# A change to a kernel

A Trainium2 kernel in Tile for eight cores. Each change is traced through the code before it is run; then its result is given, and at the end why.

## The inputs

From the reference program:

~~~python
kernel_name = 'mk_sandwich_d1_jaxref_r4_9863d5'
~~~

The reference program's inputs, by name, type and shape, before any split over the cores:

~~~text
L0_attn_hidden_states: bfloat16 [2, 2048, 1024]
L0_attn_w_qkv: bfloat16 [1536, 1024]
L0_attn_b_qkv: bfloat16 [1536]
L0_attn_w_dense: bfloat16 [1024, 1024]
L0_attn_b_dense: bfloat16 [1024]
L0_ffn_W_base: bfloat16 [1024, 1024]
L0_ffn_b_base: bfloat16 [1024]
L0_ffn_W_router: bfloat16 [8, 1024]
L0_ffn_A: bfloat16 [8, 16, 1024]
L0_ffn_B: bfloat16 [8, 1024, 16]
~~~

## The kernel

This version passes the check below. Parts that the changes do not touch are left out, as marked.

~~~python
import numpy as np
import ml_dtypes
from concourse import mybir
import concourse.bass as bass
from concourse.masks import make_identity
ACT = mybir.ActivationFunctionType
ALU = mybir.AluOpType
F32 = mybir.dt.float32
BF = mybir.dt.bfloat16
# ... lines 10 to 15 stand in the diff
        "L0_attn_w_qkv": (None, ALL8),
        "L0_attn_w_dense": (None, ("core_a", "core_b")),
        "L0_ffn_W_base": (None, ALL8),
# ... lines 19 to 22 left out
def _rope_table():
    inv = (1.0 / 1000000.0 ** (np.arange(0, 32, 2, dtype=np.float32) / 32)).astype(np.float32)
    d = np.arange(128) % 32
    tab = np.zeros((4, 128, 2, 512), np.float32)
    for c in range(4):
        tok = ((4 * np.arange(8)[:, None] + c) * 64 + np.arange(64)[None, :]).reshape(-1).astype(np.float32)
        ang = (tok[None, :] * inv[d % 16][:, None]).astype(np.float32)
# ... lines 30 to 40 stand in the diff
    w_qkv, b_qkv = ins["L0_attn_w_qkv"], ins["L0_attn_b_qkv"]
    w_dense, b_dense = ins["L0_attn_w_dense"], ins["L0_attn_b_dense"]
    W_base, b_base = ins["L0_ffn_W_base"], ins["L0_ffn_b_base"]
    W_router, A_in, B_in = ins["L0_ffn_W_router"], ins["L0_ffn_A"], ins["L0_ffn_B"]
# ... lines 45 to 57 stand in the diff
        tc.tile_pool(name="const", bufs=1) as cst,
        tc.tile_pool(name="wts", bufs=1) as wts,
        tc.tile_pool(name="work", bufs=2) as wk,
        tc.tile_pool(name="pp", bufs=6) as ppool,
        tc.tile_pool(name="small", bufs=6) as sm,
        tc.tile_pool(name="psS", bufs=2, space=bass.MemoryType.PSUM) as psS,
        tc.tile_pool(name="psV", bufs=2, space=bass.MemoryType.PSUM) as psV,
        tc.tile_pool(name="psO", bufs=2, space=bass.MemoryType.PSUM) as psO,
    ):
        WKV = wts.tile([128, 8, 512], BF, name="WKV")
        WQ = wts.tile([128, 8, 1024], BF, name="WQ")
        WD = wts.tile([128, 8, 1024], BF, name="WD")
# ... lines 70 to 176 stand in the diff
                nc.gpsimd.tensor_scalar(out=ve[:], in0=mv[:, 1:2], scalar1=EPS, scalar2=None, op0=ALU.add)
                nc.gpsimd.tensor_tensor(out=r[:], in0=ve[:], in1=mhalf[:], op=ALU.pow)
                return r
            def normed(dst, src):
                st = sm.tile([128, 2, 6], F32, tag="st", name="st")
                mv = sm.tile([128, 2], F32, tag="mv", name="mv")
                for i in range(2):
                    nc.vector.bn_stats(out=st[:, i, :], in_=src[:, i * 512 : i * 512 + 512])
                nc.vector.bn_aggr(out=mv[:], in_=st[:].rearrange("p a b -> p (a b)"))
                r = rstd_of(mv)
                nc.vector.tensor_scalar(
                    out=dst, in0=src, scalar1=mv[:, 0:1], scalar2=r[:], op0=ALU.subtract, op1=ALU.mult
                )
# ... lines 190 to 196 stand in the diff
                qb = wk.tile([128, 512], BF, tag="qb", name="qb")
                nc.vector.tensor_tensor(
                    out=qb[:, :n].rearrange("p (b t) -> p b t", b=nblk),
                    in0=ps.rearrange("p (b t) -> p b t", b=nblk),
                    in1=bias_cols.unsqueeze(2).broadcast_to([128, nblk, 128]),
# ... lines 202 to 208 stand in the diff
                sin = rope[:, 1, t * 128 : t * 128 + 128].unsqueeze(1).broadcast_to([128, nblk, 128])
                v3 = lambda a: a[:, :n].rearrange("p (b t) -> p b t", b=nblk)
                nc.vector.tensor_tensor(out=v3(t1), in0=v3(qb), in1=cos, op=ALU.mult)
                nc.vector.tensor_tensor(out=v3(t2), in0=rot.rearrange("p (b t) -> p b t", b=nblk), in1=sin, op=ALU.mult)
                nc.vector.tensor_tensor(
                    out=dst3,
                    in0=t1[:, :n].rearrange("p (b j q) -> p b j q", b=nblk, j=2),
# ... lines 216 to 230 stand in the diff
                            kps[:, h * 128 : h * 128 + 128],
                            lhsT=WKV[:, k, h * 128 : h * 128 + 128],
                            rhs=xT[:, k, :],
# ... lines 234 to 245 stand in the diff
                kdst = KGv[:, :, 1 + 2 * t : 3 + 2 * t, :].rearrange("p r b f -> p r (b f)")
# ... lines 247 to 310 stand in the diff
                    qps = psO.tile([128, 512], F32, tag="o", name="po")
                    for blk in range(4):
                        for k in range(8):
                            nc.tensor.matmul(
                                qps[:, blk * 128 : blk * 128 + 128],
                                lhsT=WQ[:, k, (h * 4 + blk) * 128 : (h * 4 + blk) * 128 + 128],
                                rhs=xnT[t][:, k, :],
                                start=(k == 0),
                                stop=(k == 7),
                            )
                    rope_apply(
# ... lines 322 to 335 stand in the diff
                    if j == 5 or j == 7:
                        tiles.append("x")
                    if j == 6:
# ... lines 339 to 371 stand in the diff
                                in_=P[0:64, :],
                                pattern=[[0, 16], [1, 64]],
                                compare_op=ALU.is_ge,
                                fill=0.0,
                                base=0,
                                channel_multiplier=-1,
# ... lines 378 to 383 stand in the diff
                            plan.append((P[:], Vd[tl[0]][:, tl[1], :], tl))
                    plan = plan[1:] + plan[:1]
                    for n, (P, V, tl) in enumerate(plan):
                        for h in range(2):
                            for bk in range(2):
                                kv = 4 * h + 2 * u + bk
                                for p in range(2):
                                    c0 = bk * 512 + h * 256 + p * 128
                                    nc.tensor.matmul(
                                        acc[:, h * 4 + bk * 2 + p, :],
                                        lhsT=P[:, c0 : c0 + 128],
                                        rhs=V[:, kv * 33 : kv * 33 + 33],
                                        start=(n == 0 and h == 0 and bk == 0 and p == 0),
# ... lines 397 to 414 stand in the diff
                    ps = psum_o(F32, 512)
                    for k in range(8):
                        nc.tensor.matmul(
                            ps, lhsT=ctxT[t][:, k, :], rhs=WD[:, k, n * 512 : n * 512 + 512], start=(k == 0), stop=(k == 7)
                        )
                    nc.vector.tensor_tensor(
                        out=y[:, n * 512 : n * 512 + 512], in0=ps, in1=bd_b[:, n * 512 : n * 512 + 512], op=ALU.add
                    )
                yn = wk.tile([128, 1024], BF, tag="yn", name="yn")
                normed(yn[:], y[:])
                x1 = wk.tile([128, 1024], BF, tag="x1", name="x1")
                nc.vector.tensor_tensor(out=x1[:], in0=yn[:], in1=xt[:, t, :], op=ALU.add)
                xn = wk.tile([128, 1024], BF, tag="xn", name="xn")
                normed(xn[:], x1[:])
                xT = wk.tile([128, 8, 128], BF, tag="x1T", name="x1T")
                transposed(xT[:], xn[:])
                hp = psum_o(F32, 512)
                for k in range(8):
                    nc.tensor.matmul(hp[:, 0:136], lhsT=xT[:, k, :], rhs=WF[:, k, 1024:1160], start=(k == 0), stop=(k == 7))
                lg = sm.tile([128, 8], F32, tag="lg", name="lg")
                nc.vector.tensor_copy(out=lg[:], in_=hp[:, 128:136])
                mx = sm.tile([128, 8], F32, tag="mx", name="mx")
                ix = sm.tile([128, 8], mybir.dt.uint32, tag="ix", name="ix")
                nc.vector.max_with_indices(mx[:], ix[:], lg[:])
                ixf = sm.tile([128, 2], F32, tag="ixf", name="ixf")
                nc.vector.tensor_copy(out=ixf[:], in_=ix[:, 0:2])
                df = sm.tile([128, 1], F32, tag="df", name="df")
                nc.vector.tensor_tensor(out=df[:], in0=mx[:, 1:2], in1=mx[:, 0:1], op=ALU.subtract)
                ee = sm.tile([128, 1], F32, tag="ee", name="ee")
                nc.scalar.activation(out=ee[:], in_=df[:], func=ACT.Exp)
                ep = sm.tile([128, 1], F32, tag="ep", name="ep")
                nc.vector.tensor_scalar(out=ep[:], in0=ee[:], scalar1=1.0, scalar2=0.5, op0=ALU.add, op1=ALU.mult)
                ww = sm.tile([128, 2], F32, tag="ww", name="ww")
                nc.vector.reciprocal(out=ww[:, 0:1], in_=ep[:])
                nc.vector.tensor_tensor(out=ww[:, 1:2], in0=ww[:, 0:1], in1=ee[:], op=ALU.mult)
                g1 = sm.tile([128, 8], F32, tag="g1", name="g1")
                g2 = sm.tile([128, 8], F32, tag="g2", name="g2")
                nc.vector.tensor_scalar(
                    out=g1[:], in0=iota8[:], scalar1=ixf[:, 0:1], scalar2=ww[:, 0:1], op0=ALU.is_equal, op1=ALU.mult
                )
                nc.vector.tensor_scalar(
                    out=g2[:], in0=iota8[:], scalar1=ixf[:, 1:2], scalar2=ww[:, 1:2], op0=ALU.is_equal, op1=ALU.mult
                )
                nc.vector.tensor_tensor(out=g1[:], in0=g1[:], in1=g2[:], op=ALU.add)
                hw = sm.tile([128, 128], BF, tag="hw", name="hw")
                nc.vector.tensor_tensor(
                    out=hw[:].rearrange("p (e r) -> p e r", e=8),
                    in0=hp[:, 0:128].rearrange("p (e r) -> p e r", e=8),
                    in1=g1[:].unsqueeze(2).broadcast_to([128, 8, 16]),
# ... lines 464 to 470 stand in the diff
                for n in range(2):
                    ps = psum_o(F32, 512)
                    for k in range(8):
                        nc.tensor.matmul(
                            ps, lhsT=xT[:, k, :], rhs=WF[:, k, n * 512 : n * 512 + 512], start=(k == 0), stop=False
                        )
                    nc.tensor.matmul(ps, lhsT=hwT[:], rhs=WF[:, 4 * n : 4 * n + 4, 1160:1288], start=False, stop=True)
                    nc.vector.tensor_tensor(
                        out=y2[:, n * 512 : n * 512 + 512], in0=ps, in1=bb_b[:, n * 512 : n * 512 + 512], op=ALU.add
                    )
                yn = wk.tile([128, 1024], BF, tag="yn", name="yn")
# ... lines 482 to 507 stand in the diff
~~~

## The check

Each version is built for the chip and then run in the instruction-level simulator with its race detector on. The run must end, and the outputs must be finite and agree with the reference within bounds. A version can fail by a data race, a semaphore race, a deadlock, NaN or inf, wrong values, a read of memory that it has not written, or a refusal by the build. The simulator fills memory that was never written with NaN and refuses most reads of bytes that still belong to an earlier tile. Tile gives a tile its slot at its first write; tiles of one tag take their slots in the order in which the code first writes them, while other ready work may be reordered; a deadlock over slots is found when the kernel is built.

## Change 1, to the kernel above

~~~diff
--- before.py
+++ after.py
@@ -10,6 +10,7 @@
 ALL8 = ("core_a", "core_b", "hbm")
 EPS = 1e-5
 SM_SCALE = 1.0 / 32.0
+SAFE_LO, SAFE_HI = 1e-25, 1e25
 def input_shard_spec():
     return {
         "L0_attn_hidden_states": ("core_a", None, None),
@@ -30,11 +31,19 @@
         tab[c, :, 0] = np.cos(ang)
         tab[c, :, 1] = np.where(d < 16, -1.0, 1.0)[:, None] * np.sin(ang)
     return tab.astype(ml_dtypes.bfloat16)
-def _perm():
-    p = np.zeros((128, 128), np.float32)
+def _consts():
+    t = np.zeros((128, 320), np.float32)
     for k in range(128):
-        p[k, k ^ 16] = 1.0
-    return p.astype(ml_dtypes.bfloat16)
+        t[k, k] = 1.0
+        t[k, 128 + (k ^ 16)] = 1.0
+        t[k, 256 + k % 64 + 1 : 320] = -1e30
+    return t.astype(ml_dtypes.bfloat16)
+def _select():
+    t = np.zeros((16, 8, 128), np.float32)
+    for g in range(8):
+        t[g, g] = 1.0
+        t[8 + g, g] = 1.0
+    return t.astype(ml_dtypes.bfloat16)
 def kernel(tc, ins, outs):
     nc = tc.nc
     x_in = ins["L0_attn_hidden_states"]
@@ -45,13 +54,14 @@
     out = outs[0]
     G = [list(range(8))]
     pid_sp = nc.sync.partition_id()
-    pid_pool = nc.gpsimd.partition_id()
+    pid_dv = nc.vector.partition_id()
     rope_dram = nc.inline_tensor(_rope_table(), name="rope_tab")
-    perm_dram = nc.inline_tensor(_perm(), name="perm_tab")
+    const_dram = nc.inline_tensor(_consts(), name="const_tab")
+    sel_dram = nc.inline_tensor(_select(), name="sel_tab")
     c_sp = nc.sync.snap(pid_sp % 4)
-    c_pl = nc.gpsimd.snap(pid_pool % 4)
+    c_dv = nc.vector.snap(pid_dv % 4)
     b4_sp = nc.sync.snap(pid_sp // 4 * 4)
-    b4_pl = nc.gpsimd.snap(pid_pool // 4 * 4)
+    b4_dv = nc.vector.snap(pid_dv // 4 * 4)
     VG = nc.dram_tensor("vgather", [8, 9, 64, 264], BF)
     OB = [nc.dram_tensor("ogather%d" % t, [8, 128, 1024], BF) for t in range(4)]
     with (
@@ -70,107 +80,88 @@
         WF = wts.tile([128, 8, 1288], BF, name="WF")
         KG = wts.tile([128, 72, 2, 64], BF, name="KG")
         KGv = KG[:].rearrange("p (r b) h k -> p r b (h k)", r=8)
-        shared = [WKV[:], WQ[:], WD[:], WF[:], KG[:], VG[:]] + [o[:] for o in OB]
-        with tc.collective(replica_groups=G, shared_outs=shared, sems=16) as cc:
+        FL = wts.tile([128, 8, 16], BF, name="FL")
+        shared = [WKV[:], WQ[:], WD[:], WF[:], KG[:], FL[:], VG[:]] + [o[:] for o in OB]
+        with tc.collective(replica_groups=G, shared_outs=shared, sems=18) as cc:
             sems = list(cc.sems)
             def bcast(dst, src, pattern, acq):
                 s = sems.pop(0)
                 inc = cc.remote_dma_broadcast_einops(dst, src, remote_sem=s, repeat=pattern)
                 cc.wait_inc(s, inc, acquire=[acq])
-            xt = wts.tile([128, 4, 1024], BF, name="xt")
-            xv = x_in[0].rearrange("(j c i) f -> c j i f", c=4, i=64)
-            def load_x():
-                for t in range(4):
-                    for jj in range(2):
-                        nc.sync.dma_start(
-                            out=xt[jj * 64 : jj * 64 + 64, t, :],
-                            in_=xv[bass.ds(c_sp, 1), 2 * t + jj].rearrange("c i f -> (c i) f"),
-                        )
-            w_nat = wts.tile([128, 2, 6, 128], BF, name="w_nat")
-            wv = w_qkv[:, :].rearrange("(h k s d) f -> k d h s f", h=2, k=4, s=6, d=32)
-            for s0, s1 in ((4, 6), (0, 4)):
-                if s0 == 0:
-                    load_x()
-                for k in range(4):
-                    for h in range(2):
-                        nc.sync.dma_start(out=w_nat[32 * k : 32 * k + 32, h, s0:s1, :], in_=wv[k, :, h, s0:s1])
-            rope = cst.tile([128, 2, 512], BF, name="rope")
-            nc.sync.dma_start(
-                out=rope[:], in_=rope_dram[bass.ds(c_sp, 1)].rearrange("c p s t -> (c p) s t")
-            )
-            perm = cst.tile([128, 128], BF, name="perm")
-            nc.sync.dma_start(out=perm[:], in_=perm_dram[:, :])
-            brow = cst.tile([10, 128], BF, name="brow")
+            ctab = cst.tile([128, 320], BF, name="ctab")
+            ident, perm, cmask = ctab[:, 0:128], ctab[:, 128:256], ctab[:, 256:320]
+            w_nat = wts.tile([96, 16, 128], BF, name="w_nat")
+            wv = w_qkv[:, :].rearrange("(k e p) f -> p e k f", k=8, e=2)
+            wnv = w_nat[:].rearrange("p (k e) f -> p e k f", e=2)
+            nc.scalar.dma_start(out=wnv[:, 1], in_=wv[:, 1])
+            nc.scalar.dma_start(out=ctab[:], in_=const_dram[:, :])
+            nc.scalar.dma_start(out=wnv[:, 0], in_=wv[:, 0])
+            brow = cst.tile([12, 128], BF, name="brow")
             bview = b_qkv[:].rearrange("(h k s d) -> h s k d", h=2, k=4, s=6, d=32)
             for h in range(2):
-                for blk in range(4):
-                    jh = (blk % 2) * 2 + blk // 2
-                    nc.sync.dma_start(
-                        out=brow[h * 4 + blk : h * 4 + blk + 1, :].rearrange("o (k d) -> o k d", k=4),
-                        in_=bview[h : h + 1, jh],
-                    )
-                nc.sync.dma_start(
-                    out=brow[8 + h : 9 + h, :].rearrange("o (k d) -> o k d", k=4), in_=bview[h : h + 1, 4]
+                nc.scalar.dma_start(
+                    out=brow[h * 6 : h * 6 + 6, :].rearrange("o (k d) -> o k d", k=4), in_=bview[h]
                 )
             bv = cst.tile([1, 256], BF, name="bv")
-            nc.sync.dma_start(
+            nc.scalar.dma_start(
                 out=bv[:].rearrange("o (k d) -> o k d", k=8),
                 in_=b_qkv[:].rearrange("(o k s d) -> o s k d", o=1, k=8, s=6)[:, 5],
             )
-            wd_nat = wts.tile([128, 8, 2, 64], BF, name="wd_nat")
-            h2_sp = nc.sync.snap(pid_sp % 2)
-            wdv = w_dense[:, :].rearrange("(n p) (k h d) -> h p n k d", p=128, k=2, h=2)
-            for k in range(2):
-                nc.sync.dma_start(
-                    out=wd_nat[:, :, k, :], in_=wdv[bass.ds(h2_sp, 1), :, :, k].rearrange("h p n d -> (h p) n d")
-                )
-            wb_nat = wts.tile([128, 8, 128], BF, name="wb_nat")
-            nc.sync.dma_start(out=wb_nat[:], in_=W_base[:, :].rearrange("(n p) d -> p n d", p=128))
-            a_nat = wts.tile([128, 128], BF, name="a_nat")
-            nc.sync.dma_start(out=a_nat[:], in_=A_in[:, :, :].rearrange("e r d -> (e r) d"))
-            r_nat = wts.tile([8, 128], BF, name="r_nat")
-            nc.sync.dma_start(out=r_nat[:], in_=W_router[:, :])
-            bb_nat = wts.tile([128, 8, 16], BF, name="bb_nat")
-            nc.sync.dma_start(out=bb_nat[:], in_=B_in[:, :, :].rearrange("e o r -> o e r"))
-            bd_b = cst.tile([128, 1024], BF, name="bd_b")
-            nc.sync.dma_start(out=bd_b[:], in_=b_dense[:].rearrange("(o f) -> o f", o=1).broadcast_to([128, 1024]))
-            bb_b = cst.tile([128, 1024], BF, name="bb_b")
-            nc.sync.dma_start(out=bb_b[:], in_=b_base[:].rearrange("(o f) -> o f", o=1).broadcast_to([128, 1024]))
-            ident = cst.tile([128, 128], BF, name="ident")
-            make_identity(nc, ident[:])
+            xt = wts.tile([128, 4, 1024], BF, name="xt")
+            xv = x_in[0].rearrange("(t jj c i) f -> c jj i t f", c=4, i=64, jj=2)
+            rope = cst.tile([128, 2, 512], BF, name="rope")
+            for lo, hi in ((0, 1), (1, 4)):
+                for jj in range(2):
+                    nc.sync.dma_start(
+                        out=xt[jj * 64 : jj * 64 + 64, lo:hi, :],
+                        in_=xv[bass.ds(c_sp, 1), jj, :, lo:hi].rearrange("c i t f -> (c i) t f"),
+                    )
+                if lo == 0:
+                    nc.sync.dma_start(
+                        out=rope[:], in_=rope_dram[bass.ds(c_sp, 1)].rearrange("c p s t -> (c p) s t")
+                    )
             ones1 = cst.tile([1, 128], BF, name="ones1")
             nc.gpsimd.memset(ones1[:], 1.0)
+            onesb = cst.tile([128, 128], BF, name="onesb")
+            nc.gpsimd.memset(onesb[:], 1.0)
             mhalf = cst.tile([128, 1], F32, name="mhalf")
             nc.gpsimd.memset(mhalf[:], -0.5)
             iota8 = cst.tile([128, 8], F32, name="iota8")
             for e in range(8):
                 nc.gpsimd.memset(iota8[:, e : e + 1], float(e))
             zero = cst.tile([64, 264], BF, name="zero")
-            nc.vector.memset(zero[:], 0.0)
-            nc.sync.dma_start(out=VG[:, 0, :, :].rearrange("r p f -> p r f"), in_=zero[:].unsqueeze(1).broadcast_to([64, 8, 264]))
-            for r in range(8):
-                nc.vector.memset(KG[:, r * 9], 0.0)
+            nc.gpsimd.memset(zero[:], 0.0)
+            nc.gpsimd.memset(KGv[:, :, 0, :], 0.0)
+            nc.scalar.dma_start(out=VG[:, 0, :, :].rearrange("r p f -> p r f"), in_=zero[:].unsqueeze(1).broadcast_to([64, 8, 264]))
             def psum_o(dt_, n):
                 t_ = psO.tile([128, 512], F32, tag="o", name="po")
                 return t_[:].bitcast(dt_)[:, :n] if dt_ != F32 else t_[:, :n]
+            ptw = [None, None]
+            for e in (1, 0):
+                ptw[e] = psS.tile([128, 1024], F32, tag="S", name="ptw")[:].bitcast(BF)[:, 0:1024]
+                for n in range(8):
+                    nc.tensor.transpose(ptw[e][:, n * 96 : n * 96 + 96], w_nat[:, 2 * n + e, :], ident[0:96, 0:96])
+            ev, od = (p[:, 0:768].rearrange("p (k s d) -> p s k d", k=8, s=3) for p in ptw)
             mkv = wts.tile([128, 512], BF, name="mkv")
-            pt = psum_o(BF, 1024)
-            for n in range(4):
-                nc.tensor.transpose(pt[:, n * 128 : n * 128 + 128], w_nat[:, n % 2, 4 + n // 2, :], ident[:])
-            nc.vector.tensor_copy(out=mkv[:], in_=pt[:, 0:512])
+            nc.scalar.copy(out=mkv[:, 0:256].rearrange("p (k d) -> p k d", k=8), in_=od[:, 1])
+            nc.scalar.copy(out=mkv[:, 256:512].rearrange("p (k d) -> p k d", k=8), in_=od[:, 2])
             bcast(WKV[:], mkv[:], "R p c -> S p R c", WKV[:])
             mq = wts.tile([128, 1024], BF, name="mq")
-            pt = psum_o(BF, 1024)
-            for n in range(8):
-                h, blk = n // 4, n % 4
-                jh = (blk % 2) * 2 + blk // 2
-                nc.tensor.transpose(pt[:, n * 128 : n * 128 + 128], w_nat[:, h, jh, :], ident[:])
-            nc.vector.tensor_copy(out=mq[:], in_=pt)
+            mqv = mq[:].rearrange("p (h b k d) -> p b h k d", h=2, b=4, k=4)
+            for s in range(4):
+                src = (ev[:, s] if s < 3 else od[:, 0]).rearrange("p (h k) d -> p h k d", h=2)
+                nc.scalar.copy(out=mqv[:, (s % 2) * 2 + s // 2], in_=src)
             bcast(WQ[:], mq[:], "R p c -> S p R c", WQ[:])
             biasT = cst.tile([128, 10], F32, name="biasT")
             pt = psum_o(BF, 1024)
-            nc.tensor.transpose(pt[:, 0:10], brow[:], ident[0:10, 0:10])
-            nc.vector.tensor_copy(out=biasT[:], in_=pt[:, 0:10])
+            nc.tensor.transpose(pt[:, 0:12], brow[:], ident[0:12, 0:12])
+            bsrc = pt[:, 0:12].rearrange("p (h s) -> p h s", h=2)
+            for h in range(2):
+                nc.vector.tensor_copy(
+                    out=biasT[:, 4 * h : 4 * h + 4].rearrange("p (q e) -> p q e", q=2),
+                    in_=bsrc[:, h, 0:4].rearrange("p (e q) -> p q e", e=2),
+                )
+            nc.vector.tensor_copy(out=biasT[:, 8:10], in_=bsrc[:, :, 4])
             def rstd_of(mv):
                 r = sm.tile([128, 1], F32, tag="rstd", name="rstd")
                 ve = sm.tile([128, 1], F32, tag="ve", name="ve")
@@ -190,7 +181,7 @@
             def transposed(dst, src):
                 pt = psum_o(BF, 1024)
                 for k in range(8):
-                    nc.tensor.transpose(pt[:, k * 128 : k * 128 + 128], src[:, k * 128 : k * 128 + 128], ident[:])
+                    nc.tensor.transpose(pt[:, k * 128 : k * 128 + 128], src[:, k * 128 : k * 128 + 128], ident)
                 nc.vector.tensor_copy(out=dst.rearrange("p k c -> p (k c)"), in_=pt)
             def rope_apply(dst3, ps, bias_cols, nblk, t):
                 n = nblk * 128
@@ -202,7 +193,7 @@
                     op=ALU.add,
                 )
                 rot = psum_o(F32, n)
-                nc.tensor.matmul(rot, lhsT=perm[:], rhs=qb[:, :n], start=True, stop=True)
+                nc.tensor.matmul(rot, lhsT=perm, rhs=qb[:, :n], start=True, stop=True)
                 t1 = wk.tile([128, 512], BF, tag="t1", name="t1")
                 t2 = wk.tile([128, 512], BF, tag="t2", name="t2")
                 cos = rope[:, 0, t * 128 : t * 128 + 128].unsqueeze(1).broadcast_to([128, nblk, 128])
@@ -216,15 +207,30 @@
                     in1=t2[:, :n].rearrange("p (b j q) -> p b j q", b=nblk, j=2),
                     op=ALU.add,
                 )
-            xnT = []
             VGf = VG[:, :, :, :].rearrange("r b p f -> (r b) p f")
-            for t in range(4):
+            src_dv, src_sp = [], []
+            for r in range(4):
+                for eng, c, b4, dst in ((nc.vector, c_dv, b4_dv, src_dv), (nc.sync, c_sp, b4_sp, src_sp)):
+                    if r == 0:
+                        dst.append(eng.snap((b4 + c) * 9 + 1))
+                    else:
+                        dst.append(eng.snap((b4 + (c + r) % 4) * 9 + (c + r) // 4))
+            is3 = nc.sync.snap((c_sp + 1) // 4)
+            row3 = nc.sync.snap((b4_sp + 3) * 9)
+            xnT, Kd, Vd = [], {}, {}
+            KX = wts.tile([128, 2, 2, 64], BF, name="KX")
+            VX56 = wts.tile([128, 264], BF, name="VX56")
+            VX7 = wts.tile([128, 264], BF, name="VX7")
+            def norm_x(t):
                 xn = wk.tile([128, 1024], BF, tag="xn", name="xn")
                 normed(xn[:], xt[:, t, :])
                 xT = wts.tile([128, 8, 128], BF, name="xnT%d" % t)
                 transposed(xT[:], xn[:])
                 xnT.append(xT)
-                kps = psS.tile([128, 1024], F32, tag="S", name="kps")
+            def piece(t):
+                xT = xnT[t]
+                kvps = psum_o(F32, 512)
+                kps, vps = kvps[:, 0:256], kvps[:, 256:512]
                 for h in range(2):
                     for k in range(8):
                         nc.tensor.matmul(
@@ -234,12 +240,11 @@
                             start=(k == 0),
                             stop=(k == 7),
                         )
-                kown = wk.tile([128, 2, 2, 64], BF, tag="kown", name="kown")
-                rope_apply(kown[:].rearrange("p j h q -> p h j q"), kps[:, 0:256], biasT[:, 8:10], 2, t)
-                vps = kps[:, 512:768]
                 for k in range(8):
                     nc.tensor.matmul(vps, lhsT=xT[:, k, :], rhs=WKV[:, k, 256:512], start=(k == 0), stop=False)
                 nc.tensor.matmul(vps, lhsT=ones1[:], rhs=bv[:], start=False, stop=True)
+                kown = wk.tile([128, 2, 2, 64], BF, tag="kown", name="kown")
+                rope_apply(kown[:].rearrange("p j h q -> p h j q"), kps, biasT[:, 8:10], 2, t)
                 vown = wk.tile([128, 8, 33], BF, tag="vown", name="vown")
                 nc.gpsimd.memset(vown[:, :, 32:33], 1.0)
                 nc.vector.tensor_copy(out=vown[:, :, 0:32], in_=vps.rearrange("p (k d) -> p k d", k=8))
@@ -247,64 +252,67 @@
                 bcast(kdst, kown[:].rearrange("p j h q -> p (j h q)"), "R p f -> S p R f", kdst)
                 vdst = VG[:, 1 + 2 * t : 3 + 2 * t, :, :].rearrange("r b p f -> r (b p) f")
                 bcast(vdst, vown[:].rearrange("p k d -> p (k d)"), "R p f -> S R p f", vdst)
-            md = wts.tile([128, 1024], BF, name="md")
-            pt = psum_o(BF, 1024)
-            for n in range(8):
-                nc.tensor.transpose(
-                    pt[:, n * 128 : n * 128 + 128], wd_nat[:, n].rearrange("p k d -> p (k d)"), ident[:]
-                )
-            nc.vector.tensor_copy(out=md[:], in_=pt)
-            bcast(WD[:], md[:], "R p f -> S p R f", WD[:])
-            mf = wts.tile([128, 1288], BF, name="mf")
-            pt = psum_o(BF, 1024)
-            for n in range(8):
-                nc.tensor.transpose(pt[:, n * 128 : n * 128 + 128], wb_nat[:, n], ident[:])
-            nc.vector.tensor_copy(out=mf[:, 0:1024], in_=pt)
-            pt = psum_o(BF, 1024)
-            nc.tensor.transpose(pt[:, 0:128], a_nat[:], ident[:])
-            nc.tensor.transpose(pt[:, 128:136], r_nat[:], ident[0:8, 0:8])
-            nc.tensor.transpose(pt[:, 136:264], bb_nat[:].rearrange("p e r -> p (e r)"), ident[:])
-            nc.vector.tensor_copy(out=mf[:, 1024:1288], in_=pt[:, 0:264])
-            bcast(WF[:], mf[:], "R p f -> S p R f", WF[:])
-            Kd, Vd = [], []
-            src_pl, src_sp = [], []
-            for r in range(4):
-                if r == 0:
-                    src_pl.append(nc.gpsimd.snap((b4_pl + c_pl) * 9 + 1))
-                    src_sp.append(nc.sync.snap((b4_sp + c_sp) * 9 + 1))
-                else:
-                    src_pl.append(nc.gpsimd.snap((b4_pl + (c_pl + r) % 4) * 9 + (c_pl + r) // 4))
-                    src_sp.append(nc.sync.snap((b4_sp + (c_sp + r) % 4) * 9 + (c_sp + r) // 4))
-            for i in range(8):
-                kd = wts.tile([128, 2, 4, 64], BF, name="Kd%d" % i)
-                vd = wts.tile([128, 2, 264], BF, name="Vd%d" % i)
+                kd = wts.tile([128, 2, 2, 4, 64], BF, name="Kd%d" % t)
+                vd = wts.tile([128, 2, 2, 264], BF, name="Vd%d" % t)
                 for r in range(4):
-                    nc.gpsimd.tensor_copy(
-                        out=kd[:, :, r, :], in_=KG[:, bass.ds(src_pl[r] + i, 1)].rearrange("p b h k -> p (b h) k")
-                    )
+                    nc.vector.tensor_copy(out=kd[:, :, :, r, :], in_=KG[:, bass.ds(src_dv[r] + 2 * t, 2)])
                     nc.sync.dma_start(
-                        out=vd[(r % 2) * 64 : (r % 2) * 64 + 64, r // 2, :],
-                        in_=VGf[bass.ds(src_sp[r] + i, 1)].rearrange("b p f -> (b p) f"),
-                    )
-                Kd.append(kd)
-                Vd.append(vd)
-            KX = wts.tile([128, 2, 2, 64], BF, name="KX")
-            VX56 = wts.tile([128, 264], BF, name="VX56")
-            VX7 = wts.tile([128, 264], BF, name="VX7")
-            for n, blk in enumerate((1, 3)):
-                nc.gpsimd.tensor_copy(
-                    out=KX[:, :, n, :],
-                    in_=KG[:, bass.ds((b4_pl + 3) * 9 + 1 + blk, 1)].rearrange("p b h k -> p (b h) k"),
-                )
-            is3 = nc.sync.snap((c_sp + 1) // 4)
-            row3 = nc.sync.snap((b4_sp + 3) * 9)
-            for dst, off in (
-                (VX56[0:64], row3 + is3 * 2),
-                (VX56[64:128], row3 + 2),
-                (VX7[0:64], row3 + 2),
-                (VX7[64:128], row3 + is3 * 4),
-            ):
-                nc.sync.dma_start(out=dst, in_=VGf[bass.ds(off, 1)].rearrange("b p f -> (b p) f"))
+                        out=vd[(r % 2) * 64 : (r % 2) * 64 + 64, :, r // 2, :],
+                        in_=VGf[bass.ds(src_sp[r] + 2 * t, 2)].rearrange("b p f -> p b f"),
+                    )
+                for i in range(2):
+                    Kd[2 * t + i] = kd[:, i]
+                    Vd[2 * t + i] = vd[:, i]
+                if t < 2:
+                    nc.vector.tensor_copy(
+                        out=KX[:, :, t, :],
+                        in_=KG[:, bass.ds((b4_dv + 3) * 9 + 2 + 2 * t, 1)].rearrange("p b h k -> p (b h) k"),
+                    )
+                todo = (
+                    ((VX56[0:64], row3 + is3 * 2), (VX56[64:128], row3 + 2), (VX7[0:64], row3 + 2)),
+                    ((VX7[64:128], row3 + is3 * 4),),
+                )
+                for dst, off in todo[t] if t < 2 else ():
+                    nc.sync.dma_start(out=dst, in_=VGf[bass.ds(off, 1)].rearrange("b p f -> (b p) f"))
+            bd_b = cst.tile([128, 1024], BF, name="bd_b")
+            bb_b = cst.tile([128, 1024], BF, name="bb_b")
+            def tail_weights():
+                wd_nat = wts.tile([128, 8, 2, 64], BF, name="wd_nat")
+                h2_sp = nc.sync.snap(pid_sp % 2)
+                wdv = w_dense[:, :].rearrange("(n p) (k h d) -> h p n k d", p=128, k=2, h=2)
+                for k in range(2):
+                    nc.sync.dma_start(
+                        out=wd_nat[:, :, k, :], in_=wdv[bass.ds(h2_sp, 1), :, :, k].rearrange("h p n d -> (h p) n d")
+                    )
+                wb_nat = wts.tile([128, 8, 128], BF, name="wb_nat")
+                nc.sync.dma_start(out=wb_nat[:], in_=W_base[:, :].rearrange("(n p) d -> p n d", p=128))
+                a_nat = wts.tile([128, 128], BF, name="a_nat")
+                nc.sync.dma_start(out=a_nat[:], in_=A_in[:, :, :].rearrange("e r d -> (e r) d"))
+                r_nat = wts.tile([8, 128], BF, name="r_nat")
+                nc.sync.dma_start(out=r_nat[:], in_=W_router[:, :])
+                bb_nat = wts.tile([128, 8, 16], BF, name="bb_nat")
+                nc.sync.dma_start(out=bb_nat[:], in_=B_in[:, :, :].rearrange("e o r -> o e r"))
+                nc.sync.dma_start(out=bd_b[:], in_=b_dense[:].rearrange("(o f) -> o f", o=1).broadcast_to([128, 1024]))
+                nc.sync.dma_start(out=bb_b[:], in_=b_base[:].rearrange("(o f) -> o f", o=1).broadcast_to([128, 1024]))
+                md = wts.tile([128, 1024], BF, name="md")
+                pt = psum_o(BF, 1024)
+                for n in range(8):
+                    nc.tensor.transpose(
+                        pt[:, n * 128 : n * 128 + 128], wd_nat[:, n].rearrange("p k d -> p (k d)"), ident
+                    )
+                nc.vector.tensor_copy(out=md[:], in_=pt)
+                bcast(WD[:], md[:], "R p f -> S p R f", WD[:])
+                mf = wts.tile([128, 1288], BF, name="mf")
+                pt = psum_o(BF, 1024)
+                for n in range(8):
+                    nc.tensor.transpose(pt[:, n * 128 : n * 128 + 128], wb_nat[:, n], ident)
+                nc.vector.tensor_copy(out=mf[:, 0:1024], in_=pt)
+                pt = psum_o(BF, 1024)
+                nc.tensor.transpose(pt[:, 0:128], a_nat[:], ident)
+                nc.tensor.transpose(pt[:, 128:136], r_nat[:], ident[0:8, 0:8])
+                nc.tensor.transpose(pt[:, 136:264], bb_nat[:].rearrange("p e r -> p (e r)"), ident)
+                nc.vector.tensor_copy(out=mf[:, 1024:1288], in_=pt[:, 0:264])
+                bcast(WF[:], mf[:], "R p f -> S p R f", WF[:])
             QT = [wts.tile([128, 2, 2, 4, 64], BF, name="QT%d" % t) for t in range(4)]
             def project_q(t):
                 for h in range(2):
@@ -322,14 +330,13 @@
                         QT[t][:, :, h].rearrange("p j b q -> p b j q"), qps[:], biasT[:, 4 * h : 4 * h + 4], 4, t
                     )
             PX = [wts.tile([128, 1024], BF, name="PX%d" % u) for u in range(2)]
+            REC = wts.tile([128, 16, 8], F32, name="REC")
             ctxT = {}
-            def exp_tile(P, S):
-                nc.scalar.activation(out=P, in_=S, func=ACT.Exp, scale=SM_SCALE)
-            def slot(j):
+            def slot(j, mrow=None):
                 t, jj = j // 2, j % 2
                 q = QT[t]
                 if jj == 0:
-                    ctxT[t] = wk.tile([128, 8, 128], BF, tag="ctxT", name="ctxT")
+                    ctxT[t] = wk.tile([128, 8, 128], BF, tag="ctxT", name="ctxT", bufs=4)
                 for u in range(2):
                     acc = psV.tile([128, 8, 33], F32, tag="acc", name="acc")
                     tiles = [(j, 0), (j, 1)] + [(i, a) for i in range(max(0, j - 3), j) for a in range(2)]
@@ -339,33 +346,56 @@
                         tiles.append("x6")
                     plan = []
                     for tl in tiles:
-                        if tl == "x6":
+                        if tl == "x6" and mrow is None:
                             plan.append((PX[u][64:128], VX56[64:128], tl))
                             continue
                         S = psS.tile([128, 1024], F32, tag="S", name="S")
+                        krows = slice(0, 128)
+                        if mrow is not None and tl == "x" and j == 5:
+                            krows = slice(0, 64)
+                        elif tl == "x6":
+                            krows = slice(64, 128)
+                        last = mrow is None
                         for h in range(2):
                             for bk in range(2):
                                 r = 2 * u + bk
                                 rows = slice(32 * r, 32 * r + 32)
                                 o = S[:, bk * 512 + h * 256 : bk * 512 + h * 256 + 256]
                                 rhs = q[rows, jj, h].rearrange("p b q -> p (b q)")
-                                if tl == "x" and j == 5:
-                                    nc.tensor.matmul(o[0:64], lhsT=KX[rows, h, 0, :], rhs=rhs, start=True, stop=True)
-                                    rhs6 = QT[3][rows, 0, h].rearrange("p b q -> p (b q)")
-                                    nc.tensor.matmul(o[64:128], lhsT=KX[rows, h, 0, :], rhs=rhs6, start=True, stop=True)
+                                if tl == "x" and j == 5 or tl == "x6":
+                                    mine = slice(64, 128) if tl == "x6" else slice(0, 64)
+                                    nc.tensor.matmul(o[mine], lhsT=KX[rows, h, 0, :], rhs=rhs, start=True, stop=last)
+                                    if mrow is None:
+                                        rhs6 = QT[3][rows, 0, h].rearrange("p b q -> p (b q)")
+                                        nc.tensor.matmul(o[64:128], lhsT=KX[rows, h, 0, :], rhs=rhs6, start=True, stop=True)
                                 elif tl == "x":
                                     nc.tensor.matmul(
-                                        o, lhsT=KX[rows, h].rearrange("p n k -> p (n k)"), rhs=rhs, start=True, stop=True
+                                        o, lhsT=KX[rows, h].rearrange("p n k -> p (n k)"), rhs=rhs, start=True, stop=last
                                     )
                                 else:
                                     i, a = tl
                                     lk = Kd[i][rows, h, 2 * a : 2 * a + 2, :].rearrange("p r k -> p (r k)")
-                                    nc.tensor.matmul(o, lhsT=lk, rhs=rhs, start=True, stop=True)
-                        if tl == "x" and j == 5:
+                                    nc.tensor.matmul(o, lhsT=lk, rhs=rhs, start=True, stop=last)
+                                if mrow is not None:
+                                    for p in range(2):
+                                        g = bk * 4 + h * 2 + p
+                                        nc.tensor.matmul(
+                                            S[krows, g * 128 : g * 128 + 128],
+                                            lhsT=SEL[:, g, krows],
+                                            rhs=mrow[u][:],
+                                            start=False,
+                                            stop=True,
+                                            skip_group_check=True,
+                                        )
+                        if mrow is not None:
+                            nc.vector.tensor_scalar(
+                                out=S[krows, :], in0=S[krows, :], scalar1=2000.0, scalar2=None, op0=ALU.min
+                            )
+                        if tl == "x" and j == 5 and mrow is None:
                             P = PX[u]
                         else:
                             P = ppool.tile([128, 1024], BF, tag="P", name="P")
-                        exp_tile(P[:], S[:])
+                        nc.scalar.activation(out=P[krows, :], in_=S[krows, :], func=ACT.Exp, scale=SM_SCALE)
                         if tl == (j, 0):
                             nc.gpsimd.affine_select(
                                 out=P[0:64, :],
@@ -378,6 +408,8 @@
                             )
                         if tl == "x" and j == 5:
                             plan.append((P[0:64], VX56[0:64], tl))
+                        elif tl == "x6":
+                            plan.append((P[64:128], VX56[64:128], tl))
                         elif tl == "x":
                             plan.append((P[:], VX7[:], tl))
                         else:
@@ -397,18 +429,64 @@
                                         stop=(n == len(plan) - 1),
                                         skip_group_check=True,
                                     )
-                    rec = sm.tile([128, 8, 1], F32, tag="rec", name="rec")
-                    nc.vector.reciprocal(out=rec[:], in_=acc[:, :, 32:33])
+                    rec = REC[:, 2 * j + u, :].unsqueeze(2)
+                    nc.vector.reciprocal(out=rec, in_=acc[:, :, 32:33])
                     cn = wk.tile([128, 8, 32], BF, tag="cn", name="cn")
                     nc.vector.tensor_tensor(
-                        out=cn[:], in0=acc[:, :, 0:32], in1=rec[:].broadcast_to([128, 8, 32]), op=ALU.mult
+                        out=cn[:], in0=acc[:, :, 0:32], in1=rec.broadcast_to([128, 8, 32]), op=ALU.mult
                     )
                     pt = psum_o(BF, 256)
                     cf = cn[:].rearrange("p g d -> p (g d)")
                     for h in range(2):
-                        nc.tensor.transpose(pt[:, h * 128 : h * 128 + 128], cf[:, h * 128 : h * 128 + 128], ident[:])
+                        nc.tensor.transpose(pt[:, h * 128 : h * 128 + 128], cf[:, h * 128 : h * 128 + 128], ident)
                     dst = ctxT[t][:].rearrange("p (h u e) t -> p u h e t", h=2, u=2)[:, u, :, :, jj * 64 : jj * 64 + 64]
                     nc.vector.tensor_copy(out=dst, in_=pt.rearrange("p (h e q) -> p h e q", h=2, e=2))
+            def row_maxima(j):
+                t, jj = j // 2, j % 2
+                out_ = []
+                for u in range(2):
+                    mneg = sm.tile([128, 8], F32, tag="mneg", name="mneg")
+                    for bk in range(2):
+                        rows = slice(32 * (2 * u + bk), 32 * (2 * u + bk) + 32)
+                        for h in range(2):
+                            for p in range(2):
+                                g = bk * 4 + h * 2 + p
+                                lq = QT[t][rows, jj, h, 2 * p : 2 * p + 2, :].rearrange("p e q -> p (e q)")
+                                S = psS.tile([128, 1024], F32, tag="S", name="S")
+                                win = list(range(max(0, j - 3), j + 1))
+                                for n, i in enumerate(win):
+                                    o = S[:, n * 256 : n * 256 + 256]
+                                    rk = Kd[i][rows, h, :, :].rearrange("p r k -> p (r k)")
+                                    nc.tensor.matmul(o, lhsT=lq, rhs=rk, start=True, stop=False)
+                                    nc.tensor.matmul(o, lhsT=ones1[:], rhs=VM[:, i, :], start=False, stop=(i != j))
+                                    if i == j:
+                                        nc.tensor.matmul(
+                                            o[:, 0:64], lhsT=ident, rhs=cmask, start=False, stop=True, skip_group_check=True
+                                        )
+                                m2 = sm.tile([128, 2], F32, tag="m2", name="m2")
+                                nc.vector.tensor_reduce(
+                                    out=m2[:, 0:1], in_=S[:, 0 : 256 * len(win)], axis=mybir.AxisListType.X, op=ALU.max
+                                )
+                                if j >= 5:
+                                    n0, vm = {5: (1, VMX[:, 0:64]), 6: (1, VMX[:, 64:128]), 7: (2, VMX[:, 128:256])}[j]
+                                    o = psum_o(F32, 64 * n0)
+                                    rk = KX[rows, h, 0:n0, :].rearrange("p n k -> p (n k)")
+                                    nc.tensor.matmul(o, lhsT=lq, rhs=rk, start=True, stop=False)
+                                    nc.tensor.matmul(o, lhsT=ones1[:], rhs=vm, start=False, stop=True)
+                                    nc.vector.tensor_reduce(out=m2[:, 1:2], in_=o, axis=mybir.AxisListType.X, op=ALU.max)
+                                    nc.vector.tensor_tensor(out=m2[:, 0:1], in0=m2[:, 0:1], in1=m2[:, 1:2], op=ALU.max)
+                                nc.vector.tensor_scalar(
+                                    out=mneg[:, g : g + 1], in0=m2[:, 0:1], scalar1=-1.0, scalar2=None, op0=ALU.mult
+                                )
+                    mhl = sm.tile([128, 16], BF, tag="mhl", name="mhl")
+                    nc.vector.tensor_copy(out=mhl[:, 0:8], in_=mneg[:])
+                    nc.vector.tensor_tensor(out=mhl[:, 8:16], in0=mneg[:], in1=mhl[:, 0:8], op=ALU.subtract)
+                    pt = psum_o(BF, 128)
+                    nc.tensor.transpose(pt[0:16, :], mhl[:], ident)
+                    mT = sm.tile([16, 128], BF, tag="mT", name="mT")
+                    nc.vector.tensor_copy(out=mT[:], in_=pt[0:16, :])
+                    out_.append(mT)
+                return out_
             def post(t):
                 y = wk.tile([128, 1024], BF, tag="y", name="y")
                 for n in range(2):
@@ -464,7 +542,7 @@
                     op=ALU.mult,
                 )
                 pt = psum_o(BF, 1024)
-                nc.tensor.transpose(pt[:, 0:128], hw[:], ident[:])
+                nc.tensor.transpose(pt[:, 0:128], hw[:], ident)
                 hwT = sm.tile([128, 128], BF, tag="hwT", name="hwT")
                 nc.vector.tensor_copy(out=hwT[:], in_=pt[:, 0:128])
                 y2 = wk.tile([128, 1024], BF, tag="y", name="y")
@@ -482,26 +560,89 @@
                 normed(yn[:], y2[:])
                 fin = wk.tile([128, 1024], BF, tag="fin", name="fin")
                 nc.vector.tensor_tensor(out=fin[:], in0=yn[:], in1=x1[:], op=ALU.add)
-                bcast(OB[t][:, :, :], fin[:], "R p f -> S R p f", OB[t][:, :, :])
+                return fin
+            def store(t):
                 for b in range(2):
                     ov = out[b].rearrange("(j c i) f -> j c i f", c=4, i=64)
                     for jj in range(2):
                         nc.sync.dma_start(
                             out=ov[2 * t + jj], in_=OB[t][4 * b : 4 * b + 4, jj * 64 : jj * 64 + 64, :]
                         )
+            def finish(t):
+                fin = post(t)
+                bcast(OB[t][:, :, :], fin[:], "R p f -> S R p f", OB[t][:, :, :])
+                store(t)
+            norm_x(0)
+            piece(0)
             project_q(0)
             slot(0)
             slot(1)
+            norm_x(1)
+            piece(1)
             project_q(1)
             slot(2)
             slot(3)
-            post(0)
+            norm_x(2)
+            piece(2)
+            norm_x(3)
+            piece(3)
             project_q(2)
             project_q(3)
-            slot(4)
-            slot(5)
-            post(1)
-            slot(6)
-            slot(7)
-            post(2)
-            post(3)
+            for j in range(4, 8):
+                slot(j)
+            rr = sm.tile([128, 2], F32, tag="rr", name="rr")
+            recf = REC[:].rearrange("p n g -> p (n g)")
+            nc.vector.tensor_reduce(out=rr[:, 0:1], in_=recf, axis=mybir.AxisListType.X, op=ALU.min)
+            nc.vector.tensor_reduce(out=rr[:, 1:2], in_=recf, axis=mybir.AxisListType.X, op=ALU.max)
+            bad = sm.tile([128, 2], BF, tag="bad", name="bad")
+            nc.vector.tensor_scalar(
+                out=bad[:, 0:1], in0=rr[:, 0:1], scalar1=SAFE_LO, scalar2=0.0, op0=ALU.is_ge, op1=ALU.is_equal
+            )
+            nc.vector.tensor_scalar(
+                out=bad[:, 1:2], in0=rr[:, 1:2], scalar1=SAFE_HI, scalar2=0.0, op0=ALU.is_le, op1=ALU.is_equal
+            )
+            fps = psum_o(F32, 2)
+            nc.tensor.matmul(fps, lhsT=onesb[:], rhs=bad[:], start=True, stop=True)
+            fl = sm.tile([128, 16], BF, tag="fl", name="fl")
+            nc.gpsimd.memset(fl[:], 0.0)
+            nc.vector.tensor_copy(out=fl[:, 0:2], in_=fps)
+            bcast(FL[:], fl[:], "R p f -> S p R f", FL[:])
+            fsum = sm.tile([128, 1], F32, tag="fsum", name="fsum")
+            nc.vector.tensor_reduce(
+                out=fsum[:], in_=FL[:].rearrange("p r f -> p (r f)"), axis=mybir.AxisListType.X, op=ALU.add
+            )
+            flag = sm.tile([128, 1], mybir.dt.int32, tag="flag", name="flag")
+            nc.vector.tensor_copy(out=flag[:], in_=fsum[:])
+            tail_weights()
+            for t in range(4):
+                finish(t)
+            unsafe = nc.values_load(flag[0:1, 0:1], min_val=0, max_val=4096)
+            with tc.If(unsafe > 0):
+                SEL = wts.tile([16, 8, 128], BF, name="SEL")
+                nc.sync.dma_start(out=SEL[:], in_=sel_dram[:, :, :])
+                VM = wts.tile([1, 8, 256], BF, name="VM")
+                VMX = wts.tile([1, 256], BF, name="VMX")
+                for i in range(8):
+                    pt = psum_o(BF, 256)
+                    for a in range(2):
+                        nc.tensor.transpose(pt[0:1, a * 128 : a * 128 + 128], Vd[i][:, a, 32:33], ident)
+                    nc.vector.tensor_scalar(
+                        out=VM[:, i, :], in0=pt[0:1, :], scalar1=-1.0, scalar2=1e30, op0=ALU.add, op1=ALU.mult
+                    )
+                pt = psum_o(BF, 256)
+                for n, vx in enumerate((VX56, VX7)):
+                    nc.tensor.transpose(pt[0:1, n * 128 : n * 128 + 128], vx[:, 32:33], ident)
+                nc.vector.tensor_scalar(
+                    out=VMX[:], in0=pt[0:1, :], scalar1=-1.0, scalar2=1e30, op0=ALU.add, op1=ALU.mult
+                )
+                again, total = sems.pop(0), 0
+                for t in range(4):
+                    for jj in range(2):
+                        slot(2 * t + jj, row_maxima(2 * t + jj))
+                    fin = post(t)
+                    total += cc.remote_dma_broadcast_einops(
+                        OB[t][:, :, :], fin[:], remote_sem=again, repeat="R p f -> S R p f"
+                    )
+                cc.wait_inc(again, total, acquire=[o[:] for o in OB])
+                for t in range(4):
+                    store(t)
~~~

### Trace

1. The hunks in order, without judgement.
- `SAFE_LO, SAFE_HI` are added. `_perm` becomes `_consts` (identity, permutation, causal mask, 320 columns), and `_select` is added.
- Partition ids and snaps move from Pool to Vector. Two inline tables replace one.
- `FL` joins the shared list, and `sems=16` becomes `sems=18`.
- `w_nat` becomes [96, 16, 128]. Weight and bias loads move to the ACT queue. `make_identity` goes, and `ident`, `perm`, `cmask` become views of `ctab`.
- The `w_qkv` transposes use two tiles of PSUM tag "S", evacuated by ScalarE. `brow` has 12 rows.
- `norm_x`/`piece` replace the loop. K and V share one bank of tag "o". `Kd`/`Vd` are gathered per t.
- The tail weights move into a function.
- `slot` gains `mrow`, `ctxT` gets `bufs=4`, and `REC` replaces `rec`.
- `row_maxima` is new, with tags mneg, m2, mhl, mT.
- `post` is split from `store` and `finish`. The end adds the flag reduction and a `tc.If` fallback with `SEL`, `VM`, `VMX`.

2. Are the weight transposes placed correctly? Row index k*192 + e*96 + p gives s = 3e + p//32. `mkv` takes `od[:, 1]` (s=4) and `od[:, 2]` (s=5): K, then V. For q, destination block (s%2)*2+s//2 gives s=0→0, 1→2, 2→1, 3→3, the inverse of the old `jh`. Each `ptw` uses 768 of 1024 bf16, which is inside one 2 KiB bank, and each 96-wide run is even. The layout agrees with the old one.

3. Is `brow` mapped right? Row h*6+s holds s. The copy `"p (e q) -> p q e"` sends s=2e+q to column 2q+e: s=1→2, s=2→1, as before. `bsrc[:, :, 4]` gives K biases in columns 8 and 9. V bias is read from s=5. This closes.

4. Are the semaphores counted? The pops are WKV, WQ, eight from the pieces, WD, WF, FL, four for OB: 2+8+2+1+4 = 17. `again` makes 18, equal to `sems=18`. In the fallback one semaphore collects four broadcasts, and the single wait asks for the full `total`. No partial count is waited on.

5. Can K and V in one bank spoil each other? `kvps[:, 0:256]` takes h=0, then h=1, then `vps`. Each `start` clears the bank's bits, but the earlier group has ended by then; the Trainium skill's PSUM page says only the bits are cleared, not the data. `rot` takes the second slot of tag "o", while `kvps` holds one. Two slots suffice, so no cycle forms.

6. Are gather indices in range? For c=3, r=0 the Vector source is (b4+3)*9+1, plus 2t up to 6, two blocks: blocks 7 and 8 of nine. For c=3, r=1: (b4+0)*9+1, the same bounds. For c=0, r=1 the start is block 0, which `memset(KGv[:, :, 0, :], 0.0)` writes, and `zero` fills it for VG. For j=5, `KX` index 0 is written at t=0 from block 2; index 1 at t=1 from block 4. Both match old `1 + blk`.

7. PSUM space: "S" is two 4 KiB tiles, four banks; "acc" two; "o" two. All eight are used, as before.

8. Does SBUF still fit? Growth is many KiB, so the bytes per partition are added. Pool wts:
- WKV 8192, WQ 16384, WD 16384, WF 20608, KG 18432: 80000.
- FL 256, w_nat 4096, xt 8192, mkv 1024, mq 2048: 95616.
- xnT four times 2048, KX 512, VX56 and VX7 1056: 105376.
- Kd 4 × 2048, Vd 4 × 2112: 122016.
- wd_nat 2048, wb_nat 2048, a_nat, r_nat, bb_nat 768, md 2048, mf 2576: 131504.
- QT 8192, PX 4096, REC 512: 144304.
- SEL 2048, VM 4096, VMX 512: 150960. Few partitions save nothing, since the bytes are reserved on all 128.

9. The other pools follow.
- const: ctab 640, brow 256, bv 512, rope 2048, ones1 256, onesb 256, mhalf 32, iota8 32, zero 544, biasT 64, bd_b 2048, bb_b 2048: 8736. Running sum 159696.
- work, two buffers: xn 2048, qb, t1, t2 3072, kown 512, vown 544, cn 512, y, yn, x1, x1T, fin 10240: 16928 × 2 = 33856. ctxT at `bufs=4` is 8192. Running sum 201744.
- pp: 6 × 2048 = 12288. Running sum 214032.
- small, six buffers: st 64, hw, hwT and mT 768, and about 21 tags of 32 bytes: about 1504 × 6 = 9024. Total about 223056.

10. What is the limit? The Trainium skill's SBUF page gives 224 KiB active, less 16 KiB of descriptor scratch, about 208 KiB usable: 212992 bytes. The total is about 10000 over. Even without the small pool, 214032 exceeds it.

11. Does the same count admit the passing version? Its wts is 142512, const about 8340, work 18976 × 2 = 37952, pp 12288, small 1024 × 6 = 6144: about 207240. That lies under 212992 by some 5.7 KB, so the counting agrees with the known pass. The change adds 8448 in wts, 4096 for ctxT, about 2900 in small and 400 in const: roughly 15.8 KB against 5.7 KB free.

12. Could tiles share space? Every wts tile has its own name, hence its own tag and slot; `SEL` and `VM` inside `tc.If` are traced and allocated whether or not the branch runs. No printed line closes a pool before the end. The excess stands.

13. Remaining places, briefly. `row_maxima` writes at most 4 × 256 fp32 in "S", each 256-run inside a bank. `mhl`, `mT`, `VM` are written before they are read. `flag` is int32 from a count. No operand given to Pool lies in PSUM.

14. Weighing: data flow, indices and semaphore counts close. The byte total is independent of any schedule and is met at the build, before any run. The residual doubt is whether the whole 16 KiB is held back, since the sum is under the raw 229376. The forecast is a refusal for lack of SBUF space.

Verdict before the run: the build refuses it (chance of passing: 27 in 100).

### Result

The version was refused by the build.

~~~text
ValueError: Not enough space for pool "pp" with 12 kb per partition, max_allocated=0 in MemoryType.SB. There was 10.78125 kb per partition left
Pool allocated at kernel.py:89
~~~

## Trying a fix

Steps 8 to 12 already found this fault. The message's pool "pp" needs 12 kb, 12288 bytes, and 10.78125 kb, 11040 bytes, were left. "small" still needs the 9024 bytes of step 9, so the shortage is 10272 bytes. Dead weight tiles can lend their slots.

~~~diff
--- before.py
+++ after.py
@@ -91,5 +91,5 @@
             ctab = cst.tile([128, 320], BF, name="ctab")
             ident, perm, cmask = ctab[:, 0:128], ctab[:, 128:256], ctab[:, 256:320]
-            w_nat = wts.tile([96, 16, 128], BF, name="w_nat")
+            w_nat = wts.tile([96, 16, 128], BF, tag="w_nat", name="w_nat")
             wv = w_qkv[:, :].rearrange("(k e p) f -> p e k f", k=8, e=2)
             wnv = w_nat[:].rearrange("p (k e) f -> p e k f", e=2)
@@ -225,5 +225,5 @@
                 xn = wk.tile([128, 1024], BF, tag="xn", name="xn")
                 normed(xn[:], xt[:, t, :])
-                xT = wts.tile([128, 8, 128], BF, name="xnT%d" % t)
+                xT = wts.tile([128, 8, 128], BF, tag="xnT%d" % t, name="xnT%d" % t)
                 transposed(xT[:], xn[:])
                 xnT.append(xT)
@@ -278,5 +278,5 @@
             bb_b = cst.tile([128, 1024], BF, name="bb_b")
             def tail_weights():
-                wd_nat = wts.tile([128, 8, 2, 64], BF, name="wd_nat")
+                wd_nat = wts.tile([128, 8, 2, 64], BF, tag="xnT0", name="wd_nat")
                 h2_sp = nc.sync.snap(pid_sp % 2)
                 wdv = w_dense[:, :].rearrange("(n p) (k h d) -> h p n k d", p=128, k=2, h=2)
@@ -285,5 +285,5 @@
                         out=wd_nat[:, :, k, :], in_=wdv[bass.ds(h2_sp, 1), :, :, k].rearrange("h p n d -> (h p) n d")
                     )
-                wb_nat = wts.tile([128, 8, 128], BF, name="wb_nat")
+                wb_nat = wts.tile([128, 8, 128], BF, tag="xnT1", name="wb_nat")
                 nc.sync.dma_start(out=wb_nat[:], in_=W_base[:, :].rearrange("(n p) d -> p n d", p=128))
                 a_nat = wts.tile([128, 128], BF, name="a_nat")
@@ -295,5 +295,5 @@
                 nc.sync.dma_start(out=bd_b[:], in_=b_dense[:].rearrange("(o f) -> o f", o=1).broadcast_to([128, 1024]))
                 nc.sync.dma_start(out=bb_b[:], in_=b_base[:].rearrange("(o f) -> o f", o=1).broadcast_to([128, 1024]))
-                md = wts.tile([128, 1024], BF, name="md")
+                md = wts.tile([128, 1024], BF, tag="xnT2", name="md")
                 pt = psum_o(BF, 1024)
                 for n in range(8):
@@ -619,7 +619,7 @@
             unsafe = nc.values_load(flag[0:1, 0:1], min_val=0, max_val=4096)
             with tc.If(unsafe > 0):
-                SEL = wts.tile([16, 8, 128], BF, name="SEL")
+                SEL = wts.tile([16, 8, 128], BF, tag="xnT3", name="SEL")
                 nc.sync.dma_start(out=SEL[:], in_=sel_dram[:, :, :])
-                VM = wts.tile([1, 8, 256], BF, name="VM")
+                VM = wts.tile([1, 8, 256], BF, tag="w_nat", name="VM")
                 VMX = wts.tile([1, 256], BF, name="VMX")
                 for i in range(8):
~~~

Four shared slots of 2048 bytes and one of 4096 save 12288 against a shortage of 10272, leaving about 2016. Each xnT tile is last read in project_q, before tail_weights and the fallback, and w_nat is last read by the early transposes, so no slot cycle should form. The risks are an uncounted allocation in "small", slot reuse inside tc.If, and a fault in the flag or fallback that the refusal hid. Chance of passing: 73 in 100.

The patched version passed the check.

The pass confirms that the pools fit with the shared slots and that the sharing brings no slot deadlock. Of the tiles whose slots are lent, only `w_nat` holds weights: the `xnT` tiles hold the normalised and transposed input. The patch cures the fault for the check, since the bytes are really freed; the patched version was not run on a chip. It gives up some freedom to overlap: `wd_nat`, `wb_nat` and `md` wait for the last reads of `xnT0`, `xnT1` and `xnT2`. No share was tested alone, and the pass does not show that the `tc.If` arm ran.

## Why change 1 failed

The Trainium skill's SBUF page gives the limit: 224 KiB less 16 KiB of scratch per partition. What the pools open at the same time reserve per partition, padded and with every tag at its full `bufs`, has to fit in it. Before the change there were no `SEL`, `VM` and `VMX`, `ctxT` had the pool's two buffers, and `small` took 6144 bytes instead of 9024, so the same `pp` and the smaller `small` fitted.

On a chip. The build refuses this version, so no program exists and nothing reaches a chip.

The trace in hindsight. Steps 8 to 11 decided it, by the real cause. Two entries in step 8 are false against the 32-byte padding that step 9 applies to `zero`: "VX56 and VX7 1056" is 1088, and "mf 2576" takes 2592. So wts is 151008, not 150960, and the running sums of step 9 are 48 short: 159696 is 159744, 201744 is 201792 and 214032 is 214080. Step 11 carries the same 48 bytes: "wts is 142512" is 142560. Step 1 is too wide where it says "Weight and bias loads move to the ACT queue": only the loads from `w_qkv` and `b_qkv` do, while those in `tail_weights` stay on `nc.sync`. None changes the outcome. The refusal settles the open doubt of step 14: 201792 bytes counted and 11040 reported free make 212832, which fits 208 KiB (212992 bytes) but for 160 bytes that the count does not explain, and not the raw 229376 bytes. Steps 2 to 6 and 13 had no run of the failing version behind them. The patched version keeps that data flow and passed, which supports them for the code that ran.

To carry over. When a change adds tiles, makes them larger or raises `bufs`, add the padded bytes of the SBUF pools that are open at the same time and hold the sum against 208 KiB, counting small-partition tiles and tiles inside `tc.If` in full.
